# A change to a kernel

A Trainium2 kernel in raw Bass. Each change is traced through the code before it is run; then its result is given, and at the end why.

## The inputs

From the reference program:

~~~python
kernel_name = 'mk_adj_preln_d2_adj_r2_24ec30'
~~~

The reference program's inputs, by name, type and shape:

~~~text
x: float32 [8192, 64]
adj: float32 [8192, 8192]
L0_gnn_t: float32 [1]
L0_gnn_B: float32 [64, 64]
L0_gnn_W1: float32 [65, 128]
L0_gnn_b1: float32 [128]
L0_gnn_W2: float32 [128, 64]
L0_gnn_b2: float32 [64]
L1_gnn_W: float32 [64, 64]
L1_gnn_att_self: float32 [8, 8]
L1_gnn_att_neigh: float32 [8, 8]
L1_gnn_bias: float32 [8, 8]
~~~

## The kernel

This version passes the check below. Parts that the changes do not touch are left out, as marked.

~~~python
from contextlib import ExitStack
import concourse.bass as bass
from concourse import mybir
F32 = mybir.dt.float32
I32 = mybir.dt.int32
U32 = mybir.dt.uint32
ALU = mybir.AluOpType
ACT = mybir.ActivationFunctionType
AX = mybir.AxisListType
P = 128
N = 8192
D = 64
HID = 128
HEADS, HD = 8, 8
NB = N // P
W = 512
S = N // W
TB = W // P
CB = 8
NC = NB // CB
RING = 4
HALF = CB * W // 2
QUAD = 32
FA = D + 2 * HEADS
EPS = 1e-5
SLOPE = 0.2
MASK = 1e10
LEAD = 505.0
HALF_SCORE = 50.0
OG = 8
QG = NB // OG
def build(nc, x, adj, adj_t, w1, w1_t, b1, t_in, w2, b2, b_t, w_gat, w_gat_t, att_self, att_neigh, bias, out):
    with ExitStack() as ctx:
        def sb(name, shape, dt=F32):
            return ctx.enter_context(nc.sbuf_tensor(name, shape, dt))
        def pb(name, shape, dt=F32):
            return ctx.enter_context(nc.psum_tensor(name, shape, dt))
        def sem(name):
            return ctx.enter_context(nc.semaphore(name))
        feats_dram = nc.dram_tensor("feats_dram", (N, D), F32, kind="Internal").ap()
        neigh_dram = nc.dram_tensor("neigh_dram", (HEADS, N), F32, kind="Internal").ap()
        ring = sb("ring", [P, RING * CB * W])
        gathered = sb("gathered", [P, NB, D])
        ones_cols = sb("ones_cols", [P, QUAD])
        h_t = sb("h_t", [P, N])
        x_pb = sb("x_pb", [P, NB, D])
        x_tq = sb("x_tq", [P, NB, D])
        feats = sb("feats", [P, NB * FA])
        max_lo = sb("max_lo", [P, HALF])
        max_hi = sb("max_hi", [P, HALF])
# ... lines 51 to 65 left out
        b_t_twice = sb("b_t_twice", [P, D])
        b_t_diag = sb("b_t_diag", [P, 2 * D])
        w1_sb = sb("w1_sb", [P, 2 * HID])
        w2_sb = sb("w2_sb", [HID, D])
        hid_bias = sb("hid_bias", [HID, 4])
        b2_row = sb("b2_row", [P, D])
        fold_rows = sb("fold_rows", [P, D])
        w_ext = sb("w_ext", [P, 2 * FA])
        w_gat_t_sb = sb("w_gat_t_sb", [D, D])
        att_diag = sb("att_diag", [D, 2 * HEADS])
        att_col = sb("att_col", [D, 2])
        head_mask = sb("head_mask", [D, HEADS])
        bias_row = sb("bias_row", [P, D])
# ... lines 79 to 85 left out
        idx_cand = sb("idx_cand", [P, TB, 8], U32)
        cls_row = sb("cls_row", [P, TB], U32)
        first = sb("first", [P, NB])
        second = sb("second", [P, NB])
        best = sb("best", [P, NB], U32)
        gap = sb("gap", [P, 4, NB])
        good = sb("good", [P, 4])
        flag = sb("flag", [1, 1], I32)
        acc = [pb(f"acc{i}", [P, W]) for i in range(2)]
        row_sums = pb("row_sums", [P, W])
        ps_hid = pb("ps_hid", [P, W])
        ps_acc = pb("ps_acc", [P, TB, 2 * D])
        ps_xb = pb("ps_xb", [P, TB, D])
        ps_turn = pb("ps_turn", [P, W])
        ps_feat = pb("ps_feat", [P, TB, FA])
        consts_in = sem("consts_in")
        att_in = sem("att_in")
        x_b2_done = sem("x_b2_done")
        x_in = [sem(f"x_in{k}") for k in range(2)]
        x_tq_in = sem("x_tq_in")
        pool_const = sem("pool_const")
# ... lines 107 to 118 left out
        chunk_in = [sem(f"chunk_in{r}") for r in range(RING)]
# ... lines 120 to 134 left out
        std_done = sem("std_done")
        h1_done = sem("h1_done")
        h1_turned = sem("h1_turned")
        h1_t_done = sem("h1_t_done")
        feat_ready = sem("feat_ready")
        feat_done = sem("feat_done")
        feat_stored = sem("feat_stored")
        runmax_done = sem("runmax_done")
        runmax_turned = sem("runmax_turned")
        cls_top = sem("cls_top")
        cls_done = sem("cls_done")
        cls_row_done = sem("cls_row_done")
        cand_in = sem("cand_in")
        cand_top = sem("cand_top")
        cand_done = sem("cand_done")
        top_kept = sem("top_kept")
        best_done = sem("best_done")
        got = [sem(f"got{g}") for g in range(QG)]
        end_chain = sem("end_chain")
        good_done = sem("good_done")
        good_count = sem("good_count")
        flag_done = sem("flag_done")
        biased = sem("biased")
        out_done = sem("out_done")
        stored = sem("stored")
        sp_past = sem("sp_past")
        pool_past = sem("pool_past")
        dve_past = sem("dve_past")
        pe_past = sem("pe_past")
# ... lines 164 to 175 left out
        gen_head = sem("gen_head")
        gen_out = sem("gen_out")
        gen_stored = sem("gen_stored")
        x_by_p = x.rearrange("(p b) d -> p b d", b=NB)
        x_by_q = x.rearrange("(s q k) d -> q s (k d)", q=P, k=TB)
        out_by_q = out.rearrange("(s q k) d -> q s (k d)", q=P, k=TB)
        feats_by_q = feats_dram.rearrange("(s q k) d -> q s (k d)", q=P, k=TB)
        classes = adj.rearrange("i (p b) -> (i p) b", b=NB)
        h_by_block = h_t[0:D, :].rearrange("d (k p m) -> d m k p", k=TB, p=P)
        h_by_k = h_t[0:D, :].rearrange("d (k n) -> d k n", k=TB)
        feats_v = feats[:, :].rearrange("q (t f) -> q t f", f=FA)
        pro_banks = [ps_turn[0:D, :].rearrange("d (k q) -> d k q", q=P),
                     ps_acc[0:D, :, :]]
        def slot(n):
            return ring[:, (n % RING) * CB * W:(n % RING + 1) * CB * W]
        def wide(a, k, n=D):
            return a.unsqueeze(2).to_broadcast([P, k, n])
        block = ctx.enter_context(nc.Block())
        @block.sync
        def _(sp):
            for k, (b0, b1_) in enumerate(((0, 2 * CB), (2 * CB, NB))):
                sp.dma_start(x_pb[:, b0:b1_, :], x_by_p[:, b0:b1_, :]).then_inc(x_in[k], 16)
            for n in range(RING):
                sp.dma_start(slot(n), adj_t[n]).then_inc(chunk_in[n % RING], 16)
            sp.dma_start(x_tq[:, :, :].rearrange("q (s k) d -> q s (k d)", k=TB), x_by_q).then_inc(x_tq_in, 16)
            def load_weights():
                for dst, src in ((w_gat_t_sb[:, :], w_gat_t), (w1_sb[0:D, 0:HID], w1), (w1_sb[D:P, HID:2 * HID], w1), (w2_sb[:, :], w2),
                                 (hid_bias[:, 0:1], b1), (hid_bias[:, 1:2], w1_t),
                                 (hid_bias[:, 2:3], t_in.to_broadcast([HID, 1])),
                                 (b_t_twice[0:D, :], b_t), (b_t_twice[D:P, :], b_t),
                                 (b_t_diag[0:D, 0:D], b_t), (b_t_diag[D:P, D:2 * D], b_t),
                                 (b2_row[:, :], b2.to_broadcast([P, D])),
                                 (w_ext[0:D, 0:D], w_gat), (w_ext[D:P, FA:FA + D], w_gat), (bias_row[:, :], bias.to_broadcast([P, D]))):
                    sp.dma_start(dst, src).then_inc(consts_in, 16)
                sp.dma_start(att_col[:, 0:1], att_self).then_inc(att_in, 16)
                sp.dma_start(att_col[:, 1:2], att_neigh).then_inc(att_in, 16)
            sp.wait_ge(pool_const, 12)
            load_weights()
            def load(s, c):
                sp.wait_ge(pe_chunk, s * NC + (c - RING + 1))
                sp.wait_ge(hi_done, s * NC + (c - RING + 1))
                sp.sem_inc(sp_past, 1)
                src = adj_t[bass.ds(s * NC + c, 1)].rearrange("a p f -> (a p) f")
                sp.dma_start(slot(c), src).then_inc(chunk_in[c % RING], 16)
            for c in range(RING, NC):
                load(0, c)
            with sp.Fori(1, S) as s:
                for c in range(NC):
                    load(s, c)
            for g in range(QG):
                sp.wait_ge(out_done, g + 1)
                ts = slice(g * OG, (g + 1) * OG)
                sp.dma_start(out_by_q[:, g * OG // TB:(g + 1) * OG // TB, :],
                             gathered[:, ts, :].rearrange("q (s k) d -> q s (k d)", k=TB)).then_inc(stored, 16)
            sp.wait_ge(stored, 16 * QG)
            sp.wait_ge(flag_done, 1)
            general = sp.value_load(flag[0:1, 0:1], min_val=0, max_val=1)
            with sp.If(general != 0):
                sp.wait_ge(gen_copied, NB // 4)
                sp.dma_start(neigh_dram, h_t[0:HEADS, :]).then_inc(gen_neigh_stored, 16)
                sp.wait_ge(gen_neigh_stored, 16)
# ... lines 237 to 257 left out
        def _(pool):
            for n, (dst, value) in enumerate(((ones[:, :], 1.0), (eps[:, :], EPS), (ones_cols[:, :], 1.0),
                                              (head_mask[:, :], 1.0), (b_t_diag[:, :], 0.0), (w_ext[:, :], 0.0), (w1_sb[:, :], 0.0),
                                              (ident[:, :], 0.0))):
                pool.memset(dst, value).then_inc(pool_const, 1)
                pool.wait_ge(pool_const, n + 1)
            pool.affine_select(out=ident[:, :], in_=ident[:, :], compare_op=ALU.not_equal, fill=1.0,
                               base=0, pattern=[[-1, P]], channel_multiplier=1).then_inc(pool_const, 1)
            pool.wait_ge(pool_const, 9)
            pool.affine_select(out=head_mask[:, :], in_=head_mask[:, :], compare_op=ALU.is_ge, fill=0.0,
                               base=0, pattern=[[-HD, HEADS]], channel_multiplier=1).then_inc(pool_const, 1)
            pool.wait_ge(pool_const, 10)
            pool.affine_select(out=head_mask[:, :], in_=head_mask[:, :], compare_op=ALU.is_ge, fill=0.0,
                               base=HD - 1, pattern=[[HD, HEADS]], channel_multiplier=-1)\
                .then_inc(pool_const, 1)
            pool.wait_ge(pool_const, 11)
            pool.iota(node[:, :].rearrange("q (s k) -> q s k", k=TB), pattern=[[W, S], [1, TB]], base=0,
                      channel_multiplier=TB)\
                .then_inc(pool_const, 1)
            pool.wait_ge(consts_in, 16 * 15)
            pool.wait_ge(x_tq_in, 16)
            def add_b2(s):
                x1 = x_tq[:, bass.ds(s * TB, TB), :]
                pool.tensor_tensor(x1, x1, b2_row[:, :].unsqueeze(1).to_broadcast([P, TB, D]),
                                   ALU.add).then_inc(x_b2_done, 1)
            with pool.Fori(0, S) as s:
                add_b2(s)
                pool.wait_ge(cls_row_done, s + 1)
                pool.sem_inc(pool_past, 1)
                for k in range(TB):
                    pool.indirect_dma_start(
                        out=cand[:, k, :], out_offset=None, in_=classes,
                        in_offset=bass.IndirectOffsetOnAxis(ap=cls_row[:, k:k + 1], axis=0),
                    ).then_inc(cand_in, 16)
            pool.wait_ge(feat_stored, 16 * S)
            pool.wait_ge(best_done, S - 1)
            for t in range(NB):
                if t == NB - TB:
                    pool.wait_ge(best_done, S)
                pool.indirect_dma_start(
                    out=gathered[:, t, :], out_offset=None, in_=feats_dram,
                    in_offset=bass.IndirectOffsetOnAxis(ap=best[:, t:t + 1], axis=0),
                ).then_inc(got[t // OG], 16)
        @block.scalar
        def _(act):
            act.wait_ge(pool_const, 12)
            def square(g):
                act.wait_ge(pro_centred, g + 1)
                if g >= 2:
                    act.wait_ge(pro_var, g - 1)
                act.activation(squares[g % 2][:, :], x_pb[:, g * CB:(g + 1) * CB, :].rearrange("p b d -> p (b d)"),
                               ACT.Square).then_inc(pro_squared, 1)
            def deviation(g):
                act.wait_ge(pro_var, g + 1)
                act.activation(pstat[:, 3, g * CB:(g + 1) * CB], pstat[:, 2, g * CB:(g + 1) * CB], ACT.Sqrt,
                               bias=eps[:, :], scale=1.0 / D).then_inc(pro_std, 1)
            def place(g):
                act.wait_ge(pro_turned, g + 1)
                for half, src in enumerate(pro_banks):
                    act.copy(h_by_block[:, g * (CB // TB) + half], src).then_inc(pro_h, 1)
            for g in range(NC + 2):
                if g < NC:
# ... lines 320 to 325 left out
            for k in range(2):
                half = slice(k * D, (k + 1) * D)
                act.copy(w_ext[half, k * FA + D:(k + 1) * FA], ps_feat[half, 0, 0:2 * HEADS]).then_inc(w_ext_done, 1)
            def tanh(s):
                act.wait_ge(hid_ready, s + 1)
                act.activation(hidden[:, :], ps_hid[:, :], ACT.Tanh, bias=hid_bias[:, 3:4])\
                    .then_inc(hid_done, 1)
            def strip_h(s):
                for k in range(2):
                    act.copy(h_strip[k * D:(k + 1) * D, :].rearrange("d (m q) -> d m q", q=P),
                             h_by_k[:, 2 * k:2 * k + 2, bass.ds(s * P, P)]).then_inc(strip_h_done, 1)
            def finish_strip(s, last=False):
                act.wait_ge(acc_full, s + 1)
# ... lines 339 to 346 left out
                act.wait_ge(var_done, s + 1)
                act.activation(stat[:, 3, :], stat[:, 2, :], ACT.Sqrt, bias=eps[:, :], scale=1.0 / D)\
                    .then_inc(std_done, 1)
                act.wait_ge(h1_turned, s + 1)
                act.activation(h1_t[:, :], (ps_hid if last else ps_turn)[:, 0:W // 2], ACT.Relu).then_inc(h1_t_done, 1)
                act.wait_ge(feat_ready, s + 1)
                act.copy(feats[:, bass.ds(s * (TB * FA), TB * FA)],
                         ps_feat[:, :, :].rearrange("q t f -> q (t f)")).then_inc(feat_done, 1)
                act.wait_ge(feat_done, s + 1)
                dst = feats_by_q[:, bass.ds(s, 1), :].rearrange("q a (k d) -> q (a k) d", d=D)
                act.dma_start(dst, feats_v[:, bass.ds(s * TB, TB), 0:D]).then_inc(feat_stored, 16)
            act.wait_ge(pro_h, 2 * NC)
            strip_h(0)
            act.wait_ge(dve_const, 4)
            with act.Fori(0, S - 1) as s:
                finish_strip(s)
            finish_strip(S - 1, last=True)
# ... lines 364 to 371 left out
        def _(dve):
            def constants():
                dve.wait_ge(consts_in, 16 * 15)
                dve.wait_ge(att_in, 32)
                dve.wait_ge(pool_const, 12)
                for k in range(2):
                    dve.tensor_scalar(att_diag[:, k * HEADS:(k + 1) * HEADS], head_mask[:, :], att_col[:, k:k + 1],
                                      None, ALU.mult).then_inc(dve_const, 1)
                dve.tensor_tensor(hid_bias[:, 3:4], hid_bias[:, 1:2], hid_bias[:, 2:3], ALU.mult)\
                    .then_inc(dve_const, 1)
# ... lines 382 to 386 left out
                dve.wait_ge(dve_const, 5)
                dve.tensor_copy(fold_rows[:, :], pstat[:, 0, 0:1].to_broadcast([P, D])).then_inc(dve_const, 1)
            def centre(g):
                b = slice(g * CB, (g + 1) * CB)
                dve.wait_ge(x_in[g >= 2], 16)
                dve.tensor_reduce(pstat[:, 0, b], x_pb[:, b, :], AX.X, ALU.add).then_inc(pro_chain, 1)
                dve.wait_ge(pro_chain, 2 * g + 1)
                dve.tensor_scalar(pstat[:, 1, b], pstat[:, 0, b], -1.0 / D, None, ALU.mult).then_inc(pro_chain, 1)
                dve.wait_ge(pro_chain, 2 * g + 2)
                dve.tensor_tensor(x_pb[:, b, :], x_pb[:, b, :], wide(pstat[:, 1, b], CB), ALU.add)\
                    .then_inc(pro_centred, 1)
            def variance(g):
                b = slice(g * CB, (g + 1) * CB)
                dve.wait_ge(pro_squared, g + 1)
                dve.tensor_reduce(pstat[:, 2, b], squares[g % 2][:, :].rearrange("p (b d) -> p b d", d=D),
                                  AX.X, ALU.add).then_inc(pro_var, 1)
            def normalise(g):
                b = slice(g * CB, (g + 1) * CB)
                dve.wait_ge(pro_std, g + 1)
                dve.reciprocal(pstat[:, 4, b], pstat[:, 3, b]).then_inc(pro_recip, 1)
                dve.wait_ge(pro_recip, g + 1)
                dve.scalar_tensor_tensor(x_pb[:, b, :], x_pb[:, b, :], 0.0, wide(pstat[:, 4, b], CB),
                                         ALU.max, ALU.mult).then_inc(pro_norm, 1)
            def fold_chunk(s, c):
                n = s * NC + c
                dve.wait_ge(chunk_in[c % RING], s * (16 * NC // RING) + 16 * (c // RING + 1))
                lo, hi = slot(c)[:, 0:HALF], slot(c)[:, HALF:2 * HALF]
                if c == 0:
                    dve.tensor_tensor(max_lo[:, :], lo, hi, ALU.max).then_inc(hi_done, 1)
                elif c == 1:
                    dve.tensor_tensor(max_hi[:, :], lo, hi, ALU.max).then_inc(hi_done, 1)
                else:
                    dve.wait_ge(hi_done, n)
                    dve.tensor_tensor(max_lo[:, :], max_lo[:, :], lo, ALU.max).then_inc(lo_done, 1)
                    dve.tensor_tensor(max_hi[:, :], max_hi[:, :], hi, ALU.max).then_inc(hi_done, 1)
            def fold_maxima(s):
                dve.wait_ge(hi_done, s * NC + NC)
                dve.wait_ge(lo_done, s * (NC - 2) + NC - 2)
                dve.tensor_tensor(max_lo[:, :], max_lo[:, :], max_hi[:, :], ALU.max).then_inc(fold, 1)
                dve.wait_ge(fold, s * 2 + 1)
                dve.tensor_tensor(max_lo[:, 0:2 * W], max_lo[:, 0:2 * W], max_lo[:, 2 * W:4 * W], ALU.max)\
                    .then_inc(fold, 1)
                dve.wait_ge(fold, s * 2 + 2)
                dve.tensor_tensor(runmax[:, :], max_lo[:, 0:W], max_lo[:, W:2 * W], ALU.max)\
                    .then_inc(runmax_done, 1)
            def search_classes(s):
                ts = bass.ds(s * TB, TB)
                dve.wait_ge(runmax_turned, s + 1)
                dve.sem_inc(dve_past, 1)
                for k in range(TB):
                    dve.max(top_cls[:, k, :], ps_turn[:, k * P:(k + 1) * P]).then_inc(cls_top, 1)
                dve.wait_ge(cls_top, s * TB + TB)
                dve.sem_inc(dve_past, 1)
                for k in range(TB):
                    dve.max_index(idx_cls[:, k, :], top_cls[:, k, :], ps_turn[:, k * P:(k + 1) * P])\
                        .then_inc(cls_done, 1)
                dve.tensor_copy(first[:, ts], top_cls[:, :, 0]).then_inc(top_kept, 1)
                dve.wait_ge(cls_done, s * TB + TB)
                dve.scalar_tensor_tensor(cls_row[:, :], node[:, ts], float(P), idx_cls[:, :, 0], ALU.mult, ALU.add)\
                    .then_inc(cls_row_done, 1)
            def search_candidates(s):
                ts = bass.ds(s * TB, TB)
                dve.wait_ge(cand_in, s * (16 * TB) + 16 * TB)
                dve.sem_inc(dve_past, 1)
                for k in range(TB):
                    dve.max(top_cand[:, k, :], cand[:, k, :]).then_inc(cand_top, 1)
                dve.wait_ge(cand_top, s * TB + TB)
                dve.sem_inc(dve_past, 1)
                for k in range(TB):
                    dve.max_index(idx_cand[:, k, :], top_cand[:, k, :], cand[:, k, :]).then_inc(cand_done, 1)
                dve.tensor_tensor(second[:, ts], top_cls[:, :, 1], top_cand[:, :, 1], ALU.max)\
                    .then_inc(top_kept, 1)
                dve.wait_ge(cand_done, s * TB + TB)
                dve.scalar_tensor_tensor(best[:, ts], idx_cls[:, :, 0], float(NB), idx_cand[:, :, 0],
                                         ALU.mult, ALU.add).then_inc(best_done, 1)
            def residual(s):
                x1 = x_tq[:, bass.ds(s * TB, TB), :]
                c0 = s * 6
                dve.wait_ge(acc_tq_done, s + 1)
                dve.tensor_tensor(tmp[:, :, :], ps_xb[:, :, :],
                                  acc_tq[:, :, D:D + 1].to_broadcast([P, TB, D]), ALU.mult).then_inc(chain, 1)
                dve.wait_ge(chain, c0 + 1)
                dve.tensor_tensor(tmp[:, :, :], acc_tq[:, :, 0:D], tmp[:, :, :], ALU.subtract).then_inc(chain, 1)
                dve.wait_ge(chain, c0 + 2)
                dve.wait_ge(x_b2_done, s + 1)
                dve.tensor_tensor(x1, x1, tmp[:, :, :], ALU.add).then_inc(x1_done, 1)
                dve.wait_ge(x1_done, s + 1)
                dve.sem_inc(dve_past, 1)
                dve.tensor_reduce(stat[:, 0, :], x1, AX.X, ALU.add).then_inc(chain, 1)
                dve.wait_ge(chain, c0 + 3)
                dve.tensor_scalar(stat[:, 1, :], stat[:, 0, :], -1.0 / D, None, ALU.mult).then_inc(chain, 1)
                dve.wait_ge(chain, c0 + 4)
                dve.tensor_tensor(cen[:, :, :], x1, wide(stat[:, 1, :], TB), ALU.add).then_inc(chain, 1)
                dve.wait_ge(chain, c0 + 5)
                dve.tensor_tensor(tmp[:, :, :], cen[:, :, :], cen[:, :, :], ALU.mult).then_inc(chain, 1)
                dve.wait_ge(chain, c0 + 6)
                dve.tensor_reduce(stat[:, 2, :], tmp[:, :, :], AX.X, ALU.add).then_inc(var_done, 1)
            def scale_h1(s):
                dve.wait_ge(std_done, s + 1)
                dve.reciprocal(rstd[:, :], stat[:, 3, :]).then_inc(h1_done, 1)
                dve.wait_ge(h1_done, 2 * s + 1)
                dve.tensor_tensor(h1[:, :, :], cen[:, :, :], wide(rstd[:, :], TB), ALU.mult).then_inc(h1_done, 1)
            def strip(s):
                dve.wait_ge(runmax_done, s)
                for c in range(NC):
                    fold_chunk(s, c)
                    if c == 3:
                        search_classes(s - 1)
                        residual(s - 1)
                    if c == 4:
                        scale_h1(s - 1)
                    if c == 6:
                        search_candidates(s - 1)
                dve.wait_ge(runmax_turned, s)
                fold_maxima(s)
# ... lines 502 to 509 left out
                    variance(g)
            constants()
            fold_chunk(0, NC - 1)
            fold_maxima(0)
            with dve.Fori(1, S) as s:
                strip(s)
            residual(S - 1)
            scale_h1(S - 1)
            search_classes(S - 1)
            search_candidates(S - 1)
            dve.wait_ge(top_kept, 2 * S)
            dve.tensor_scalar(gap[:, 1, :], first[:, :], -1.0, MASK, ALU.add, ALU.mult).then_inc(end_chain, 1)
            dve.tensor_scalar(gap[:, 2, :], second[:, :], -1.0, MASK, ALU.add, ALU.mult).then_inc(end_chain, 1)
            dve.wait_ge(end_chain, 2)
            dve.tensor_tensor(gap[:, 3, :], gap[:, 1, :], gap[:, 2, :], ALU.subtract).then_inc(end_chain, 1)
            dve.wait_ge(end_chain, 3)
            dve.tensor_reduce(good[:, 0:1], gap[:, 3, :], AX.X, ALU.min).then_inc(end_chain, 1)
            dve.wait_ge(feat_done, S)
            dve.tensor_reduce(good[:, 1:2], feats_v[:, :, D:FA], AX.XY, ALU.max, apply_absolute_value=True)\
                .then_inc(end_chain, 1)
            dve.wait_ge(end_chain, 5)
            dve.tensor_scalar(good[:, 2:3], good[:, 0:1], LEAD, None, ALU.is_ge).then_inc(end_chain, 1)
            dve.wait_ge(end_chain, 6)
            dve.scalar_tensor_tensor(good[:, 3:4], good[:, 1:2], HALF_SCORE, good[:, 2:3], ALU.is_le, ALU.mult)\
                .then_inc(good_done, 1)
            dve.wait_ge(good_count, 1)
            dve.tensor_scalar(flag[:, :], ps_hid[0:1, 0:1], P - 0.5, None, ALU.is_lt).then_inc(flag_done, 1)
            for g in range(QG):
                ts = slice(g * OG, (g + 1) * OG)
                dve.wait_ge(got[g], 16 * OG)
                dve.tensor_tensor(gathered[:, ts, :], gathered[:, ts, :],
                                  bias_row[:, :].unsqueeze(1).to_broadcast([P, OG, D]), ALU.add).then_inc(biased, 1)
                dve.wait_ge(biased, g + 1)
                dve.scalar_tensor_tensor(gathered[:, ts, :].rearrange("q t d -> q (t d)"),
                                         gathered[:, ts, :].rearrange("q t d -> q (t d)"), 0.0,
                                         x_tq[:, ts, :].rearrange("q t d -> q (t d)"),
                                         ALU.max, ALU.add).then_inc(out_done, 1)
            dve.wait_ge(flag_done, 1)
            general = dve.value_load(flag[0:1, 0:1], min_val=0, max_val=1)
            with dve.If(general != 0):
                row, neigh, sc = ring[:, 0:N], ring[:, N:2 * N], h_t[:, :]
                for g in range(NB // 4):
                    dve.wait_ge(gen_turned, g + 1)
                    dve.tensor_copy(h_t[0:HEADS, g * W:(g + 1) * W].rearrange("h (q k) -> h k q", k=TB),
                                    acc[g % 2][0:HEADS, :].rearrange("h (k q) -> h k q", k=TB)).then_inc(gen_copied, 1)
                dve.wait_ge(out_done, QG)
                dve.wait_ge(stored, 16 * QG)
                dve.sem_inc(gen_head, 1)
                with dve.Fori(0, NB) as ib:
                    dve.wait_ge(gen_row_in, ib * 16 + 16)
                    dve.tensor_scalar(row, row, -1.0, MASK, ALU.add, ALU.mult).then_inc(gen_mask, 1)
                    with dve.Fori(0, HEADS) as h:
                        n = ib * HEADS + h
                        c0 = n * 7
                        dve.wait_ge(gen_neigh_in, n * 16 + 16)
                        dve.tensor_copy(gap[:, 3, 0:1], feats[:, bass.ds(ib * FA + D + h, 1)]).then_inc(gen_chain, 1)
                        dve.wait_ge(gen_chain, c0 + 1)
                        dve.tensor_scalar(sc, neigh, gap[:, 3, 0:1], None, ALU.add).then_inc(gen_chain, 1)
                        dve.wait_ge(gen_chain, c0 + 2)
                        dve.scalar_tensor_tensor(sc, sc, SLOPE, sc, ALU.mult, ALU.max).then_inc(gen_chain, 1)
                        dve.wait_ge(gen_chain, c0 + 3)
                        dve.wait_ge(gen_mask, ib * 2 + 1)
                        dve.tensor_tensor(sc, sc, row, ALU.add).then_inc(gen_chain, 1)
                        dve.wait_ge(gen_chain, c0 + 4)
                        dve.tensor_reduce(gap[:, 0, 0:1], sc, AX.X, ALU.max).then_inc(gen_chain, 1)
                        dve.wait_ge(gen_chain, c0 + 5)
                        dve.tensor_scalar(gap[:, 1, 0:1], gap[:, 0, 0:1], -1.0, None, ALU.mult).then_inc(gen_max, 1)
                        for g in range(NB // 4):
                            dve.wait_ge(gen_p_turned, n * (NB // 4) + g + 1)
# ... lines 579 to 584 left out
                        dve.tensor_scalar(cen[:, 0:1, :].rearrange("q a d -> q (a d)")[:, bass.ds(h * HD, HD)],
                                          ps_hid[:, 0:HD], gap[:, 3, 1:2], None, ALU.mult).then_inc(gen_chain, 1)
                        dve.wait_ge(gen_chain, c0 + 7)
                        dve.sem_inc(gen_head, 1)
                    dve.tensor_tensor(h1[:, 0, :], cen[:, 0, :], bias_row[:, :], ALU.add).then_inc(gen_mask, 1)
                    dve.wait_ge(gen_mask, ib * 2 + 2)
                    dve.scalar_tensor_tensor(tmp[:, 0, :], h1[:, 0, :], 0.0,
                                             x_tq[:, bass.ds(ib, 1), :].rearrange("q a d -> q (a d)"),
                                             ALU.max, ALU.add).then_inc(gen_out, 1)
        @block.tensor
        def _(pe):
            def turn_first(g):
                pe.wait_ge(pro_norm, g + 1)
                if g:
                    pe.wait_ge(pro_h, 2 * g)
                for k in range(CB):
                    last = pe.transpose(pro_banks[k // 4][:, k % 4, :], x_pb[:, g * CB + k, :], ident[:, :])
                last.then_inc(pro_turned, 1)
            def arrived(s, c):
                pe.wait_ge(chunk_in[c % RING], s * (16 * NC // RING) + 16 * (c // RING + 1))
            def products(c):
                for b in range(CB):
                    at = (b % 2) * D
                    last = pe.matmul(acc[0][at:at + D, :], x_pb[:, c * CB + b, :], slot(c)[:, b * W:(b + 1) * W],
                                     start=(c == 0 and b < 2), stop=(c == NC - 1 and b >= CB - 2))
                return last
            def sums(c):
                for b in range(CB):
                    at = (b % 4) * QUAD
                    last = pe.matmul(row_sums[at:at + QUAD, :], ones_cols[:, :], slot(c)[:, b * W:(b + 1) * W],
                                     start=(c == 0 and b < 4), stop=(c == NC - 1 and b >= CB - 4))
                return last
            def mlp_hidden(s):
                pe.wait_ge(strip_h_done, 2 * s + 2)
                for k in range(2):
                    last = pe.matmul(ps_hid[:, k * (W // 2):(k + 1) * (W // 2)], w1_sb[:, k * HID:(k + 1) * HID],
                                     h_strip[:, :], start=True, stop=True)
                last.then_inc(hid_ready, 1)
# ... lines 623 to 639 left out
            def turn_maxima(s):
                pe.wait_ge(runmax_done, s + 1)
                for k in range(TB):
                    last = pe.transpose(ps_turn[:, k * P:(k + 1) * P], runmax[:, k * P:(k + 1) * P], ident[:, :])
                last.then_inc(runmax_turned, 1)
            def turn_h1(s, bank):
                pe.wait_ge(h1_done, 2 * s + 2)
                pe.sem_inc(pe_past, 1)
                for m in range(2):
                    last = pe.transpose(bank[:, m * P:(m + 1) * P],
                                        h1[:, 2 * m:2 * m + 2, :].rearrange("q t d -> q (t d)"), ident[:, :])
                last.then_inc(h1_turned, 1)
            def features(s):
                pe.wait_ge(h1_t_done, s + 1)
                for m in range(2):
                    last = pe.matmul(ps_feat[:, 2 * m:2 * m + 2, :].rearrange("q t f -> q (t f)"),
                                     h1_t[:, m * P:(m + 1) * P], w_ext[:, :], start=True, stop=True)
                last.then_inc(feat_ready, 1)
            def strip(s):
                pe.wait_ge(rows_copied, s)
                for c in (0, 1):
                    arrived(s, c)
                    sums(c)
                turn_maxima(s - 1)
                turn_sums(s - 1)
                for c in (0, 1):
                    products(c).then_inc(pe_chunk, 1)
                for c in (2, 3):
                    arrived(s, c)
                    products(c)
                for c in (2, 3):
                    sums(c).then_inc(pe_chunk, 1)
                for c in (4, 5):
                    arrived(s, c)
                    sums(c)
                turn_h1(s - 1, ps_turn)
                for c in (4, 5):
                    products(c).then_inc(pe_chunk, 1)
                for c in (6, 7):
                    arrived(s, c)
                    last = products(c)
                last.then_inc(acc_full, 1)
                features(s - 1)
                for c in (6, 7):
                    sums(c).then_inc(pe_chunk, 1)
                mlp_hidden(s)
# ... lines 686 to 728 left out
                        def turn(g):
                            if g >= 2:
                                pe.wait_ge(gen_p_copied, n * (NB // 4) + g - 1)
                            neighbours = h_t[:, g * W:(g + 1) * W].rearrange("p (q k) -> p k q", k=TB)
                            for k in range(4):
                                last = pe.transpose(acc[g % 2][:, k * P:(k + 1) * P], neighbours[:, k], ident[:, :])
                            last.then_inc(gen_p_turned, 1)
# ... lines 736 to 748 left out
def kernel(x, adj, L0_gnn_t, L0_gnn_B, L0_gnn_W1, L0_gnn_b1, L0_gnn_W2, L0_gnn_b2,
# ... lines 750 to 754 left out
    w1 = np.asarray(L0_gnn_W1)
    w_gat = np.asarray(L1_gnn_W)
# ... lines 757 to 760 left out
        "adj_t": tiles.reshape(S * NC, P, CB * W),
# ... lines 762 to 776 left out
    ins = [nc.dram_tensor(n, a.shape, mybir.dt.from_np(a.dtype), kind="ExternalInput").ap() for n, a in arrays.items()]
    out = nc.dram_tensor("out", (N, D), F32, kind="ExternalOutput").ap()
# ... lines 779 to 782 left out
~~~

## The check

Each version is built for the chip and then run in the instruction-level simulator with its race detector on. The run must end, and the outputs must be finite and agree with the reference within bounds. A version can fail by a data race, a semaphore race, a deadlock, NaN or inf, wrong values, a read of memory that it has not written, or a refusal by the build. The simulator fills memory that was never written with NaN and refuses most reads of bytes that still belong to an earlier tile.

## Change 1, to the kernel above

~~~diff
--- before.py
+++ after.py
@@ -27,8 +27,11 @@
 MASK = 1e10
 LEAD = 505.0
 HALF_SCORE = 50.0
-OG = 8
-QG = NB // OG
+SLOTS = 8
+SPAN = 8192
+WINDOWS = ((11, 0, 1), (12, 1, 5), (13, 5, 9), (14, 9, 13), (15, 13, 15))
+EARLY = 13 * TB
+LATE = 15 * TB
 def build(nc, x, adj, adj_t, w1, w1_t, b1, t_in, w2, b2, b_t, w_gat, w_gat_t, att_self, att_neigh, bias, out):
     with ExitStack() as ctx:
         def sb(name, shape, dt=F32):
@@ -37,7 +40,7 @@
             return ctx.enter_context(nc.psum_tensor(name, shape, dt))
         def sem(name):
             return ctx.enter_context(nc.semaphore(name))
-        feats_dram = nc.dram_tensor("feats_dram", (N, D), F32, kind="Internal").ap()
+        agg_dram = nc.dram_tensor("agg_dram", (N, D), F32, kind="Internal").ap()
         neigh_dram = nc.dram_tensor("neigh_dram", (HEADS, N), F32, kind="Internal").ap()
         ring = sb("ring", [P, RING * CB * W])
         gathered = sb("gathered", [P, NB, D])
@@ -89,7 +92,22 @@
         second = sb("second", [P, NB])
         best = sb("best", [P, NB], U32)
         gap = sb("gap", [P, 4, NB])
-        good = sb("good", [P, 4])
+        good = sb("good", [P, 6])
+        agg = sb("agg", [P, TB * D])
+        agg_last = sb("agg_last", [P, TB, D])
+        is_late = sb("is_late", [P, LATE])
+        late_key = sb("late_key", [P, LATE])
+        late_span = sb("late_span", [P, LATE], I32)
+        late_base = sb("late_base", [P, SLOTS], I32)
+        late_none = sb("late_none", [P, SLOTS], I32)
+        late_top = sb("late_top", [P, SLOTS])
+        late_int = sb("late_int", [P, SLOTS], U32)
+        late_s = sb("late_s", [P, SLOTS], U32)
+        late_at = sb("late_at", [P, SLOTS])
+        late_k = sb("late_k", [P, SLOTS], U32)
+        late_from = sb("late_from", [P, SLOTS], U32)
+        late_row = sb("late_row", [P, SLOTS], U32)
+        late_agg = max_hi[:, 0:SLOTS * D].rearrange("q (k d) -> q k d", d=D)
         flag = sb("flag", [1, 1], I32)
         acc = [pb(f"acc{i}", [P, W]) for i in range(2)]
         row_sums = pb("row_sums", [P, W])
@@ -138,7 +156,11 @@
         h1_t_done = sem("h1_t_done")
         feat_ready = sem("feat_ready")
         feat_done = sem("feat_done")
-        feat_stored = sem("feat_stored")
+        zero_stored = sem("zero_stored")
+        agg_chain = sem("agg_chain")
+        agg_stored = sem("agg_stored")
+        agg_last_ready = sem("agg_last_ready")
+        agg_last_stored = sem("agg_last_stored")
         runmax_done = sem("runmax_done")
         runmax_turned = sem("runmax_turned")
         cls_top = sem("cls_top")
@@ -149,12 +171,15 @@
         cand_done = sem("cand_done")
         top_kept = sem("top_kept")
         best_done = sem("best_done")
-        got = [sem(f"got{g}") for g in range(QG)]
+        got = [sem(f"got{w}") for w in range(len(WINDOWS) + 1)]
+        late_chain = sem("late_chain")
+        late_ready = sem("late_ready")
+        late_in = sem("late_in")
+        late_out = sem("late_out")
         end_chain = sem("end_chain")
         good_done = sem("good_done")
         good_count = sem("good_count")
         flag_done = sem("flag_done")
-        biased = sem("biased")
         out_done = sem("out_done")
         stored = sem("stored")
         sp_past = sem("sp_past")
@@ -179,7 +204,7 @@
         x_by_p = x.rearrange("(p b) d -> p b d", b=NB)
         x_by_q = x.rearrange("(s q k) d -> q s (k d)", q=P, k=TB)
         out_by_q = out.rearrange("(s q k) d -> q s (k d)", q=P, k=TB)
-        feats_by_q = feats_dram.rearrange("(s q k) d -> q s (k d)", q=P, k=TB)
+        agg_by_q = agg_dram.rearrange("(s q k) d -> q s (k d)", q=P, k=TB)
         classes = adj.rearrange("i (p b) -> (i p) b", b=NB)
         h_by_block = h_t[0:D, :].rearrange("d (k p m) -> d m k p", k=TB, p=P)
         h_by_k = h_t[0:D, :].rearrange("d (k n) -> d k n", k=TB)
@@ -193,24 +218,13 @@
         block = ctx.enter_context(nc.Block())
         @block.sync
         def _(sp):
-            for k, (b0, b1_) in enumerate(((0, 2 * CB), (2 * CB, NB))):
+            def load_x(k, b0, b1_):
                 sp.dma_start(x_pb[:, b0:b1_, :], x_by_p[:, b0:b1_, :]).then_inc(x_in[k], 16)
-            for n in range(RING):
-                sp.dma_start(slot(n), adj_t[n]).then_inc(chunk_in[n % RING], 16)
-            sp.dma_start(x_tq[:, :, :].rearrange("q (s k) d -> q s (k d)", k=TB), x_by_q).then_inc(x_tq_in, 16)
-            def load_weights():
-                for dst, src in ((w_gat_t_sb[:, :], w_gat_t), (w1_sb[0:D, 0:HID], w1), (w1_sb[D:P, HID:2 * HID], w1), (w2_sb[:, :], w2),
-                                 (hid_bias[:, 0:1], b1), (hid_bias[:, 1:2], w1_t),
-                                 (hid_bias[:, 2:3], t_in.to_broadcast([HID, 1])),
-                                 (b_t_twice[0:D, :], b_t), (b_t_twice[D:P, :], b_t),
-                                 (b_t_diag[0:D, 0:D], b_t), (b_t_diag[D:P, D:2 * D], b_t),
-                                 (b2_row[:, :], b2.to_broadcast([P, D])),
-                                 (w_ext[0:D, 0:D], w_gat), (w_ext[D:P, FA:FA + D], w_gat), (bias_row[:, :], bias.to_broadcast([P, D]))):
-                    sp.dma_start(dst, src).then_inc(consts_in, 16)
-                sp.dma_start(att_col[:, 0:1], att_self).then_inc(att_in, 16)
-                sp.dma_start(att_col[:, 1:2], att_neigh).then_inc(att_in, 16)
-            sp.wait_ge(pool_const, 12)
-            load_weights()
+            load_x(0, 0, 2 * CB)
+            sp.dma_start(slot(0), adj_t[0]).then_inc(chunk_in[0], 16)
+            load_x(1, 2 * CB, NB)
+            for n in range(1, RING):
+                sp.dma_start(slot(n), adj_t[n]).then_inc(chunk_in[n], 16)
             def load(s, c):
                 sp.wait_ge(pe_chunk, s * NC + (c - RING + 1))
                 sp.wait_ge(hi_done, s * NC + (c - RING + 1))
@@ -219,15 +233,23 @@
                 sp.dma_start(slot(c), src).then_inc(chunk_in[c % RING], 16)
             for c in range(RING, NC):
                 load(0, c)
+            sp.dma_start(x_tq[:, :, :].rearrange("q (s k) d -> q s (k d)", k=TB), x_by_q).then_inc(x_tq_in, 16)
             with sp.Fori(1, S) as s:
                 for c in range(NC):
                     load(s, c)
-            for g in range(QG):
-                sp.wait_ge(out_done, g + 1)
-                ts = slice(g * OG, (g + 1) * OG)
-                sp.dma_start(out_by_q[:, g * OG // TB:(g + 1) * OG // TB, :],
-                             gathered[:, ts, :].rearrange("q (s k) d -> q s (k d)", k=TB)).then_inc(stored, 16)
-            sp.wait_ge(stored, 16 * QG)
+            sp.dma_start(out_by_q[:, S - 1, :], x_pb[:, 0:TB, :].rearrange("q k d -> q (k d)")).then_inc(stored, 16)
+            sp.wait_ge(got[len(WINDOWS) - 1], 16 * (LATE - EARLY))
+            sp.wait_ge(agg_last_ready, 2)
+            sp.dma_start(agg_by_q[:, S - 1, :], agg_last[:, :, :].rearrange("q k d -> q (k d)")).then_inc(agg_last_stored, 16)
+            def store(n, t0, t1):
+                sp.wait_ge(out_done, n + 1)
+                sp.dma_start(out_by_q[:, t0 // TB:t1 // TB, :],
+                             gathered[:, t0:t1, :].rearrange("q (s k) d -> q s (k d)", k=TB)).then_inc(stored, 16)
+            store(0, 0, EARLY)
+            store(1, EARLY, LATE)
+            sp.wait_ge(late_out, 16 * SLOTS)
+            store(2, LATE, NB)
+            sp.wait_ge(stored, 16 * 4)
             sp.wait_ge(flag_done, 1)
             general = sp.value_load(flag[0:1, 0:1], min_val=0, max_val=1)
             with sp.If(general != 0):
@@ -274,14 +296,46 @@
             pool.iota(node[:, :].rearrange("q (s k) -> q s k", k=TB), pattern=[[W, S], [1, TB]], base=0,
                       channel_multiplier=TB)\
                 .then_inc(pool_const, 1)
+            def load_weights():
+                for dst, src in ((w_gat_t_sb[:, :], w_gat_t), (w1_sb[0:D, 0:HID], w1), (w1_sb[D:P, HID:2 * HID], w1), (w2_sb[:, :], w2),
+                                 (hid_bias[:, 0:1], b1), (hid_bias[:, 1:2], w1_t),
+                                 (hid_bias[:, 2:3], t_in.to_broadcast([HID, 1])),
+                                 (b_t_twice[0:D, :], b_t), (b_t_twice[D:P, :], b_t),
+                                 (b_t_diag[0:D, 0:D], b_t), (b_t_diag[D:P, D:2 * D], b_t),
+                                 (b2_row[:, :], b2.to_broadcast([P, D])),
+                                 (w_ext[0:D, 0:D], w_gat), (w_ext[D:P, FA:FA + D], w_gat), (bias_row[:, :], bias.to_broadcast([P, D]))):
+                    pool.dma_start(dst, src).then_inc(consts_in, 16)
+                pool.dma_start(att_col[:, 0:1], att_self).then_inc(att_in, 16)
+                pool.dma_start(att_col[:, 1:2], att_neigh).then_inc(att_in, 16)
+            pool.wait_ge(pool_const, 12)
+            load_weights()
+            pool.memset(agg[:, :], 0.0).then_inc(pool_const, 1)
+            pool.iota(late_span[:, :], pattern=[[-SPAN, LATE]], base=(NB - 1) * SPAN, channel_multiplier=0).then_inc(pool_const, 1)
+            pool.iota(late_base[:, :], pattern=[[0, SLOTS]], base=(S - 1) * W + TB - 1, channel_multiplier=TB)\
+                .then_inc(pool_const, 1)
+            pool.iota(late_none[:, :], pattern=[[0, SLOTS // TB], [SPAN, TB]], base=0, channel_multiplier=0).then_inc(pool_const, 1)
+            pool.wait_ge(pool_const, 16)
+            for z in range(WINDOWS[0][0], S):
+                pool.dma_start(agg_by_q[:, z, :], agg[:, :]).then_inc(zero_stored, 16)
             pool.wait_ge(consts_in, 16 * 15)
             pool.wait_ge(x_tq_in, 16)
+            pool.wait_ge(zero_stored, 16 * (S - WINDOWS[0][0]))
             def add_b2(s):
                 x1 = x_tq[:, bass.ds(s * TB, TB), :]
                 pool.tensor_tensor(x1, x1, b2_row[:, :].unsqueeze(1).to_broadcast([P, TB, D]),
                                    ALU.add).then_inc(x_b2_done, 1)
-            with pool.Fori(0, S) as s:
-                add_b2(s)
+            def store_agg(s):
+                pool.wait_ge(feat_done, s + 1)
+                a = feats_v[:, bass.ds(s * TB, TB), 0:D]
+                pool.tensor_tensor(agg[:, :].rearrange("q (k d) -> q k d", d=D), a,
+                                   bias_row[:, :].unsqueeze(1).to_broadcast([P, TB, D]), ALU.add).then_inc(agg_chain, 1)
+                pool.wait_ge(agg_chain, s * 2 + 1)
+                pool.sem_inc(pool_past, 1)
+                pool.tensor_scalar(agg[:, :], agg[:, :], 0.0, None, ALU.max).then_inc(agg_chain, 1)
+                pool.wait_ge(agg_chain, s * 2 + 2)
+                pool.dma_start(agg_by_q[:, bass.ds(s, 1), :].rearrange("q a f -> q (a f)"), agg[:, :]).then_inc(agg_stored, 16)
+                pool.wait_ge(agg_stored, s * 16 + 16)
+            def fetch_candidates(s):
                 pool.wait_ge(cls_row_done, s + 1)
                 pool.sem_inc(pool_past, 1)
                 for k in range(TB):
@@ -289,15 +343,56 @@
                         out=cand[:, k, :], out_offset=None, in_=classes,
                         in_offset=bass.IndirectOffsetOnAxis(ap=cls_row[:, k:k + 1], axis=0),
                     ).then_inc(cand_in, 16)
-            pool.wait_ge(feat_stored, 16 * S)
-            pool.wait_ge(best_done, S - 1)
-            for t in range(NB):
-                if t == NB - TB:
-                    pool.wait_ge(best_done, S)
+            def gather(w, t0, t1):
+                for t in range(t0, t1):
+                    pool.indirect_dma_start(
+                        out=gathered[:, t, :], out_offset=None, in_=agg_dram,
+                        in_offset=bass.IndirectOffsetOnAxis(ap=best[:, t:t + 1], axis=0),
+                    ).then_inc(got[w], 16)
+            def round_(s):
+                add_b2(s)
+                store_agg(s - 1)
+                fetch_candidates(s)
+            add_b2(0)
+            fetch_candidates(0)
+            n0 = WINDOWS[0][0]
+            with pool.Fori(1, n0) as s:
+                round_(s)
+            for w, (known, s0, s1) in enumerate(WINDOWS):
+                add_b2(known)
+                if w:
+                    pool.wait_ge(got[w - 1], 16 * TB * (WINDOWS[w - 1][2] - WINDOWS[w - 1][1]))
+                store_agg(known - 1)
+                pool.wait_ge(best_done, s1)
+                if known < S - 1:
+                    gather(w, s0 * TB, s0 * TB + TB)
+                    fetch_candidates(known)
+                    gather(w, s0 * TB + TB, s1 * TB)
+                else:
+                    gather(w, s0 * TB, s1 * TB)
+                    fetch_candidates(known)
+            pool.wait_ge(agg_last_stored, 16)
+            pool.wait_ge(late_ready, 2)
+            for k in range(SLOTS):
                 pool.indirect_dma_start(
-                    out=gathered[:, t, :], out_offset=None, in_=feats_dram,
-                    in_offset=bass.IndirectOffsetOnAxis(ap=best[:, t:t + 1], axis=0),
-                ).then_inc(got[t // OG], 16)
+                    out=late_agg[:, k, :], out_offset=None, in_=agg_dram,
+                    in_offset=bass.IndirectOffsetOnAxis(ap=late_from[:, k:k + 1], axis=0),
+                ).then_inc(late_in, 16)
+            pool.wait_ge(best_done, S)
+            gather(len(WINDOWS), LATE, LATE + 2)
+            pool.wait_ge(late_in, 16 * SLOTS)
+            pool.wait_ge(stored, 16 * 3)
+            def scatter(k):
+                pool.indirect_dma_start(
+                    out=out, out_offset=bass.IndirectOffsetOnAxis(ap=late_row[:, k:k + 1], axis=0),
+                    in_=late_agg[:, k, :], in_offset=None, compute_op=ALU.add,
+                ).then_inc(late_out, 16)
+            for k in range(TB):
+                scatter(k)
+            gather(len(WINDOWS), LATE + 2, NB)
+            pool.wait_ge(late_out, 16 * TB)
+            for k in range(TB, SLOTS):
+                scatter(k)
         @block.scalar
         def _(act):
             act.wait_ge(pool_const, 12)
@@ -350,11 +445,10 @@
                 act.wait_ge(h1_turned, s + 1)
                 act.activation(h1_t[:, :], (ps_hid if last else ps_turn)[:, 0:W // 2], ACT.Relu).then_inc(h1_t_done, 1)
                 act.wait_ge(feat_ready, s + 1)
+                if last:
+                    act.wait_ge(agg_last_ready, 1)
                 act.copy(feats[:, bass.ds(s * (TB * FA), TB * FA)],
                          ps_feat[:, :, :].rearrange("q t f -> q (t f)")).then_inc(feat_done, 1)
-                act.wait_ge(feat_done, s + 1)
-                dst = feats_by_q[:, bass.ds(s, 1), :].rearrange("q a (k d) -> q (a k) d", d=D)
-                act.dma_start(dst, feats_v[:, bass.ds(s * TB, TB), 0:D]).then_inc(feat_stored, 16)
             act.wait_ge(pro_h, 2 * NC)
             strip_h(0)
             act.wait_ge(dve_const, 4)
@@ -513,10 +607,48 @@
             fold_maxima(0)
             with dve.Fori(1, S) as s:
                 strip(s)
+            search_classes(S - 1)
             residual(S - 1)
             scale_h1(S - 1)
-            search_classes(S - 1)
+            dve.wait_ge(best_done, S - 1)
+            dve.wait_ge(pool_const, 16)
+            for known, s0, s1 in WINDOWS:
+                dve.tensor_scalar(is_late[:, s0 * TB:s1 * TB], best[:, s0 * TB:s1 * TB], float(known * W), None, ALU.is_ge)\
+                    .then_inc(late_chain, 1)
+            dve.tensor_tensor(late_key[:, :], best[:, 0:LATE], late_span[:, :], ALU.add).then_inc(late_chain, 1)
+            n = len(WINDOWS) + 1
+            dve.wait_ge(late_chain, n)
+            dve.tensor_tensor(late_key[:, :], late_key[:, :], is_late[:, :], ALU.mult).then_inc(late_chain, 1)
+            dve.tensor_reduce(good[:, 4:5], is_late[:, :], AX.X, ALU.add).then_inc(late_chain, 1)
+            dve.wait_ge(late_chain, n + 1)
+            dve.max(late_top[:, :], late_key[:, :]).then_inc(late_chain, 1)
+            dve.wait_ge(late_chain, n + 3)
+            dve.tensor_tensor(late_int[:, :], late_top[:, :], late_none[:, :], ALU.max).then_inc(late_chain, 1)
+            dve.wait_ge(late_chain, n + 4)
+            dve.tensor_scalar(late_from[:, :], late_int[:, :], SPAN - 1, None, ALU.bitwise_and).then_inc(late_ready, 1)
+            dve.tensor_scalar(late_s[:, :], late_int[:, :], 13, NB - TB, ALU.logical_shift_right, ALU.bitwise_and)\
+                .then_inc(late_chain, 1)
+            dve.tensor_scalar(late_k[:, :], late_int[:, :], 13, TB - 1, ALU.logical_shift_right, ALU.bitwise_and)\
+                .then_inc(late_chain, 1)
+            dve.wait_ge(late_chain, n + 6)
+            dve.scalar_tensor_tensor(late_at[:, :], late_s[:, :], -float(P), late_base[:, :], ALU.mult, ALU.add)\
+                .then_inc(late_chain, 1)
+            dve.wait_ge(late_chain, n + 7)
+            dve.tensor_tensor(late_row[:, :], late_at[:, :], late_k[:, :], ALU.subtract).then_inc(late_ready, 1)
+            dve.wait_ge(feat_ready, S)
+            dve.tensor_tensor(agg_last[:, :, :], ps_feat[:, :, 0:D], bias_row[:, :].unsqueeze(1).to_broadcast([P, TB, D]),
+                              ALU.add).then_inc(agg_last_ready, 1)
+            dve.wait_ge(agg_last_ready, 1)
+            dve.tensor_scalar(agg_last[:, :, :], agg_last[:, :, :], 0.0, None, ALU.max).then_inc(agg_last_ready, 1)
+            def add_x1(t0, t1):
+                dve.tensor_tensor(gathered[:, t0:t1, :], gathered[:, t0:t1, :], x_tq[:, t0:t1, :], ALU.add)\
+                    .then_inc(out_done, 1)
+            for w in range(len(WINDOWS) - 1):
+                dve.wait_ge(got[w], 16 * TB * (WINDOWS[w][2] - WINDOWS[w][1]))
+            add_x1(0, EARLY)
             search_candidates(S - 1)
+            dve.wait_ge(got[len(WINDOWS) - 1], 16 * (LATE - EARLY))
+            add_x1(EARLY, LATE)
             dve.wait_ge(top_kept, 2 * S)
             dve.tensor_scalar(gap[:, 1, :], first[:, :], -1.0, MASK, ALU.add, ALU.mult).then_inc(end_chain, 1)
             dve.tensor_scalar(gap[:, 2, :], second[:, :], -1.0, MASK, ALU.add, ALU.mult).then_inc(end_chain, 1)
@@ -530,20 +662,15 @@
             dve.wait_ge(end_chain, 5)
             dve.tensor_scalar(good[:, 2:3], good[:, 0:1], LEAD, None, ALU.is_ge).then_inc(end_chain, 1)
             dve.wait_ge(end_chain, 6)
-            dve.scalar_tensor_tensor(good[:, 3:4], good[:, 1:2], HALF_SCORE, good[:, 2:3], ALU.is_le, ALU.mult)\
+            dve.scalar_tensor_tensor(good[:, 5:6], good[:, 4:5], float(SLOTS), good[:, 2:3], ALU.is_le, ALU.mult)\
+                .then_inc(end_chain, 1)
+            dve.wait_ge(end_chain, 7)
+            dve.scalar_tensor_tensor(good[:, 3:4], good[:, 1:2], HALF_SCORE, good[:, 5:6], ALU.is_le, ALU.mult)\
                 .then_inc(good_done, 1)
             dve.wait_ge(good_count, 1)
             dve.tensor_scalar(flag[:, :], ps_hid[0:1, 0:1], P - 0.5, None, ALU.is_lt).then_inc(flag_done, 1)
-            for g in range(QG):
-                ts = slice(g * OG, (g + 1) * OG)
-                dve.wait_ge(got[g], 16 * OG)
-                dve.tensor_tensor(gathered[:, ts, :], gathered[:, ts, :],
-                                  bias_row[:, :].unsqueeze(1).to_broadcast([P, OG, D]), ALU.add).then_inc(biased, 1)
-                dve.wait_ge(biased, g + 1)
-                dve.scalar_tensor_tensor(gathered[:, ts, :].rearrange("q t d -> q (t d)"),
-                                         gathered[:, ts, :].rearrange("q t d -> q (t d)"), 0.0,
-                                         x_tq[:, ts, :].rearrange("q t d -> q (t d)"),
-                                         ALU.max, ALU.add).then_inc(out_done, 1)
+            dve.wait_ge(got[len(WINDOWS)], 16 * (NB - LATE))
+            add_x1(LATE, NB)
             dve.wait_ge(flag_done, 1)
             general = dve.value_load(flag[0:1, 0:1], min_val=0, max_val=1)
             with dve.If(general != 0):
@@ -552,8 +679,8 @@
                     dve.wait_ge(gen_turned, g + 1)
                     dve.tensor_copy(h_t[0:HEADS, g * W:(g + 1) * W].rearrange("h (q k) -> h k q", k=TB),
                                     acc[g % 2][0:HEADS, :].rearrange("h (k q) -> h k q", k=TB)).then_inc(gen_copied, 1)
-                dve.wait_ge(out_done, QG)
-                dve.wait_ge(stored, 16 * QG)
+                dve.wait_ge(out_done, 3)
+                dve.wait_ge(stored, 16 * 4)
                 dve.sem_inc(gen_head, 1)
                 with dve.Fori(0, NB) as ib:
                     dve.wait_ge(gen_row_in, ib * 16 + 16)
~~~

### Trace

1. Hunks in order.
- Constants: `OG`/`QG` become `SLOTS`, `SPAN`, `WINDOWS`, `EARLY`=52, `LATE`=60.
- DRAM: `feats_dram` becomes `agg_dram`.
- SBUF: `agg`, `agg_last`, the `late_*` tiles, `good` 6 wide, and `late_agg` aliased on `max_hi`.
- Semaphores: `feat_stored`, `biased` go; agg, late and zero ones arrive.
- SP: reordered loads, weights moved out, a placeholder store into `out`, `agg_last` store, three output stores.
- Pool: weights, zero strips, `store_agg`, windowed gathers, scatter-add.
- ACT: feature store removed, a wait added before the last copy.
- DVE: tail reordered, late-index arithmetic, `add_x1`, one more flag term; general path waits 3 and 64.

2. Start-up. Pool issues 15 transfers on `consts_in` and 2 on `att_in`, matching waits 240 and 32. They follow `pool_const` 12, so the memsets under `w_ext`, `b_t_diag` and `w1_sb` have landed. `pool_const` then climbs to 16, and its waits at 12 and 16 name complete prefixes. Does the late `x_tq` load starve Pool into a cycle? SP's `load(0,c)` needs only `pe_chunk` and `hi_done`; the DVE's `constants()` needs Pool transfers issued before `x_tq_in`. No cycle.

3. Pool's strip counts. Before the loop come `add_b2(0)` and `fetch_candidates(0)`. The loop runs s=1..10, storing strips 0..9 and fetching 1..10. The windows use known=11..15, storing 10..14 and fetching 11..15. `agg_last` is strip 15. At s=0 `agg_chain` waits 1 and 2; at s=14, 29 and 30. `agg_stored` reaches 16 to 240, and each wait ends before `agg` is rewritten. The five zero stores from `agg` are waited at 80 first.

4. Can a gather read unwritten DRAM, or race with a strip store? Window 0 runs after strips 0..10 are stored; 11..15 hold zeros. Window w waits for `got[w-1]` before `store_agg(known-1)`: 64 after window 0, 256 after window 1. SP waits `got[4]` at 16*8=128 before storing `agg_last`. Each overwrite therefore follows the earlier gather.

5. Cycles between Pool and DVE. In DVE `strip(12)`, `search_candidates(11)` needs window 0's `fetch_candidates(11)`. Window 0 needs `feat_done` 11, from `features(10)` in PE strip 11, and `best_done` 1. At known=15, `best_done` 15 comes from DVE `strip(15)` at c=6, whose fetch 14 was issued in window 3. `add_b2(15)` stands before those waits, so `residual(15)` can finish.

6. The DVE tail now calls `search_classes(S-1)` before `residual`. It needs `runmax_turned` 16. The PE tail is left out, so its order of `turn_maxima(15)` and `turn_h1(15)` cannot be read. The printed strip turns maxima first, and the last `h1_t` read uses `ps_hid` rather than `ps_turn`, which agrees with maxima staying in `ps_turn`. No printed line shows a cycle.

7. Late chain: five `is_late` writes plus `late_key` give n=6. Product gives 7, count 8, max 9, `late_int` 10, `late_s` 11, `late_k` 12, `late_at` 13. The waits 6, 7, 9, 10, 12, 13 each cover the operand read next; VectorE is a strict FIFO queue per the Trainium skill's PSUM page.

8. Arithmetic. The key is (63-t)*8192+best, below 2^19, exact in fp32. Shifted by 13 it gives 63-t; masks 60 and 3 give 4(15-s) and 3-k. Row: 15*512+3+4q-512(15-s)-(3-k)=512s+4q+k, as `out_by_q` numbers it. Empty slots get 0..3 times 8192, hence rows in strip 15; the smallest real key has 63-59=4, so the two cannot mix.

9. Duplicate scatter rows? Inside one DMA rows differ by q. Empty slots j and j+4 share rows, and the DMA page of the Trainium skill warns that overlapping accumulates lose data. `pool.wait_ge(late_out, 16 * TB)` separates the halves. Real slots of one partition have different t.

10. Scatter against stores. Pool waits `stored` 48; only the placeholder and stores 0 and 1 can have been issued, since store 2 waits `late_out` 128. So the targets are written, including strip 15 from finite `x_pb`. Store 2 then overwrites the empty-slot additions. DVE does not need store 2 before `add_x1(LATE, NB)`, and `got[5]` receives 2+2 gathers, matching 64.

11. `late_agg` aliases `max_hi`. Its last fold read comes before `runmax_done`, far ahead of `late_ready` 2, for which Pool waits. `late_from` and `late_row` are complete by that count.

12. PSUM: DVE reads `ps_feat` after `feat_ready` 16; ACT's last copy waits `agg_last_ready` 1, set when that read completes. DVE itself waits for nothing from that copy until `feat_done` much later. No collision or cycle. Pool touches only SBUF copies.

13. More than eight late entries in a partition? For uniform choices the mean is 1.25+4+3+2+0.5=10.75, so overflow may be common. It is caught: `good[:, 4:5]` counts all entries and `is_le` 8 multiplies into the verdict, sending the run to the general path. That path's row loop starts after `stored` 64 and `out_done` 3, so partial results are overwritten. Its cost rises, but the printed lines show no value error. `end_chain` 7 follows its added increment.

14. Space: the new tiles add about 3 KiB per partition. Several tiles are left out, so the total cannot be formed; the large visible ones are near 185 KB, leaving some doubt. The bitwise operations act on U32 tiles, and the new Pool arithmetic is fp32 on SBUF.

15. Weighing: no certain fault appears. The riskiest access is the scatter-add into `out`, closed by `pool.wait_ge(stored, 16 * 3)`, the split at `late_out` 64, and store 2's wait for 128. Remaining doubts are space, the unseen PE tail and possible general-path length. A pass is forecast.

Verdict before the run: it passes the check (chance of passing: 69 in 100).

### Result

The version passed the check. It also gave the right result on a Trainium2 chip.

## Why change 1 passed

A near version failed with a data race:

~~~text
PsumBankConflict: PSUM bank conflict (core 0): Activation READ(ps_feat) and the earlier DVE READ(ps_feat) both use PSUM bank 7, partitions 0-31, and nothing orders them: the earlier instruction is DVE instruction #812 and engine Activation is only synchronized with DVE instructions through #796.
Prior Instruction I-1412 : DVE TensorTensor wait:S[feat_ready]>=16 out=[dt.float32@agg_last_set:[[256, 128], [1, 256]]] in=[dt.float32@ps_feat_set:[[320, 128], [80, 4], [1, 64]], dt.float32@bias_row_set:[[64, 128], [0, 4], [1, 64]]] op=AluOpType.add  update:S[agg_last_ready]++1
[cut]
~~~

From that version to this one (the hunks that bear on the fault; 6 others are left out):

~~~diff
--- before.py
+++ after.py
@@ -437,4 +446,6 @@
                 act.activation(h1_t[:, :], (ps_hid if last else ps_turn)[:, 0:W // 2], ACT.Relu).then_inc(h1_t_done, 1)
                 act.wait_ge(feat_ready, s + 1)
+                if last:
+                    act.wait_ge(agg_last_ready, 1)
                 act.copy(feats[:, bass.ds(s * (TB * FA), TB * FA)],
                          ps_feat[:, :, :].rearrange("q t f -> q (t f)")).then_inc(feat_done, 1)
~~~

The change makes the DVE a second reader of `ps_feat`. `agg_last` is built by `dve.tensor_tensor(agg_last[:, :, :], ps_feat[:, :, 0:D], ...)` after `feat_ready` 16. In the last strip the ACT copy into `feats` waits for that same count, so `feat_ready` alone releases both engines at once.

The line that holds is `act.wait_ge(agg_last_ready, 1)` under `if last:`. The first increment of `agg_last_ready` is made by that DVE add, and the second comes from the `ALU.max` that itself waits for 1. Count 1 therefore means the PSUM read is over. The add needs nothing from the ACT copy, so no cycle forms.

The near version lacks those two lines. Its message names the pair: an Activation READ of `ps_feat` against the DVE READ in I-1412, the TensorTensor waiting on `feat_ready` 16, in bank 7, partitions 0-31, with ACT synchronised only through DVE #796 while the read is #812.

The deciding rule stands in the message and in the Trainium skill's PSUM page: two engines may not use one bank and quadrant at once, reads against reads included. By that page the near version would likely raise a collision on silicon (not run). Before the change, the printed strip code had only ACT reading `ps_feat`, so no such order was needed.

The trace in hindsight. The forecast was right. Step 12 decided it: it named both readers of `ps_feat`, the wait at `agg_last_ready` 1, and the absence of a cycle. 

Recounted: `late_chain` ends at 13, `agg_stored` at 15 × 16 = 240, the late mean is 1.25 + 4 + 3 + 2 + 0.5 = 10.75, and the new tiles with the wider `good` add 3064 bytes per partition.

Step 6 rested on the left-out PE tail, and step 14 on a total that could not be formed. The result settles both doubts: the run ended and the build found space. It does not show whether step 13's overflow occurred, since either path is written to give the right values.

To carry over. When a change gives a PSUM tile a second reading engine, check that one engine's read is ordered after the other's, as here by a wait for a semaphore set by it: a shared wait on the producer alone leaves the two reads unordered in one bank and quadrant.
